# A change to a kernel

A Trainium2 kernel in raw Bass. Each change is traced through the code before it is run; then its result is given, and at the end why.

## The inputs

From the reference program:

~~~python
kernel_name = 'mk_macaron_d1_jaxref_r8_6294f9'
~~~

The reference program's inputs, by name, type and shape:

~~~text
L0_attn_u: float32 [2, 1024, 512]
L0_attn_Lambda_ri: float32 [64, 2]
L0_attn_p_ri: float32 [64, 2]
L0_attn_q_ri: float32 [64, 2]
L0_attn_Vc_ri: float32 [64, 64, 2]
L0_attn_Ct_ri: float32 [1, 64, 2]
L0_attn_Bp: float32 [64, 1]
L0_attn_D: float32 [1]
L0_attn_log_step: float32 [1]
L0_ffn_gate_q: int32 [1376, 512]
L0_ffn_gate_scale: float32 [1376]
L0_ffn_gate_A: float32 [512, 32]
L0_ffn_gate_B: float32 [32, 1376]
L0_ffn_up_q: int32 [1376, 512]
L0_ffn_up_scale: float32 [1376]
L0_ffn_up_A: float32 [512, 32]
L0_ffn_up_B: float32 [32, 1376]
L0_ffn_down_q: int32 [512, 1376]
L0_ffn_down_scale: float32 [512]
L0_ffn_down_A: float32 [1376, 32]
L0_ffn_down_B: float32 [32, 512]
~~~

## The kernel

This version passes the check below. Parts that the changes do not touch are left out, as marked.

~~~python
from contextlib import ExitStack
import concourse.bass as bass
from concourse import mybir
ALU = mybir.AluOpType
ACT = mybir.ActivationFunctionType
F32, F16, I32 = mybir.dt.float32, mybir.dt.float16, mybir.dt.int32
P = 128
Q_ZERO, Q_STEP, LR_SCALE, EPS = 7.5, 0.005, 0.02, 1e-5
Z_SCALE = 2.0 ** 11
A_SCALE = B_SCALE = 2.0 ** 8
P_SCALE = 2.0 ** 4
H_SCALE = 2.0 ** 2
LR_OUT = LR_SCALE / (P_SCALE * B_SCALE)
CHUNKS = [(0, 2), (2, 5), (5, 8), (8, 11)]
def s4_macaron(nc, x_d, state_d, step_d, gq_d, uq_d, dq_d, scales_d, ds_d, a_d, b_d, da_d, db_d,
               omega_d, opk_d, tab_d, out_d):
    T, H = x_d.shape
    I = gq_d.shape[1]
    R = b_d.shape[0] // 4
    NS = state_d.shape[0]
    KH = H // P
    M = -(-I // P)
    LAST = I - (M - 1) * P
    SUBS = T // P
    TILES = T // 512
    TS = 4
    L = H
    rows = [P] * (M - 1) + [LAST]
# ... lines 29 to 31 left out
    def uses(n, m):
        return n * (EVEN if m % 2 == 0 else ODD) + m // 2
    with ExitStack() as ctx:
        def sb(name, shape, dt=F32):
# ... lines 36 to 42 stand in the diff
        DQ = (M + 1) // 2
# ... lines 44 to 52 stand in the diff
        scales = sb("scales", [P, 2, M])
        d_scale = sb("d_scale", [P, H])
# ... lines 55 to 60 stand in the diff
        veps = sb("veps", [P, TS, 1])
        rstd = sb("rstd", [P, TS, 1])
        minus_half = sb("minus_half", [P, SUBS])
        c_stats = sb("c_stats", [P, 6])
        c_meanvar = sb("c_meanvar", [P, 2])
        c_nmean = sb("c_nmean", [P, SUBS])
        c_bias = sb("c_bias", [P, SUBS])
        c_veps = sb("c_veps", [P, SUBS])
        c_rstd = sb("c_rstd", [P, SUBS])
        zs = sb("zs", [P, 2, H])
        z16 = sb("z16", [P, TS, 2, H], F16)
        p_stack = sb("p_stack", [P, 2, 2, 4, R], F16)
        ident = sb("ident", [P, P])
        ident16 = sb("ident16", [P, P], F16)
        state = sb("state", [NS, 9 + 2 * NS])
        lam, pv, lv, bp, vct = (state[:, 0:2], state[:, 2:4],
                                state[:, 4:8].rearrange("n (i c) -> n i c", i=2),
                                state[:, 8:9], state[:, 9:9 + 2 * NS].rearrange("n (c m) -> n c m", c=2))
        step_in = sb("step_in", [P, 2])
        nlam = sb("nlam", [NS, 2])
        a_step = sb("a_step", [NS, 3])
        rr = sb("rr", [NS, 2, 2])
        omega_im = sb("omega_im", [NS, L])
        w1 = sb("w1", [NS, 8])
        w2 = sb("w2", [NS, 8])
        vt = sb("vt", [NS, 2, 2])
# ... lines 87 to 90 left out
        ones = sb("ones", [1, P])
        k_max = sb("k_max", [1, 1])
        k_scale = sb("k_scale", [P, 2])
# ... lines 94 to 114 left out
        silu, h32 = parts(work, [(P, 2, 512)] * 2)
        b_raw, a_raw = parts(work, [(P, 2, I), (P, KH, 2 * R)])
        da_raw, db_raw = parts(hT, [(P, M, R), (P, H)], start=raw_at)
        den, dsq, res = parts(dq_raw, [(NS, 2, L), (NS, 2, L), (NS, 2, L)])
        tab, omega_re = parts(gq_raw, [(P, 2, KH, L), (NS, 2, L)])
        phase, ptmp, toep, dtmp, dsum, czT_low = parts(
            uq_raw, [(P, 2, KH, P), (P, 2, P), (P, L), (P, 2, H), (P, H), (P, TS * H)])
        czs, = parts(uq_raw, [(P, 2, H)])
        cz16, toep16, czT_high = parts(gq_raw, [(P, TS * H), (P, L), (P, TS * H)])
        cz16 = cz16.bitcast(F16).rearrange("p (j a h) -> p j a h", j=TS, a=2)
        czT = [t.bitcast(F16).rearrange("p (j a k t) -> p j a k t", j=TS, a=2, k=KH)
               for t in (czT_low, czT_high)]
        toep16 = toep16.bitcast(F16).rearrange("p (a m) -> p a m", a=2)
# ... lines 128 to 136 left out
        s_kin = sem("s4_inputs_loaded")
# ... lines 138 to 144 left out
        s_dcast = sem("down_cast")
# ... lines 146 to 150 left out
        s_dhi = sem("low_rank_down_hi_ready")
        s_dw = sem("low_rank_down_ready")
        s_k = sem("dve_s4_step")
        s_kp = sem("pool_s4_step")
# ... lines 155 to 160 stand in the diff
        s_phase = sem("s4_phase_ready")
        s_toep = sem("s4_toeplitz_mm")
        s_tcopy = sem("s4_toeplitz_copied")
        s_masked = sem("s4_toeplitz_masked")
        s_max = sem("s4_toeplitz_max")
        s_maxmm = sem("s4_max_everywhere")
        s_split = sem("s4_toeplitz_split")
        class Ffn:
            def __init__(self):
                def s(what):
                    return sem(f"ffn_{what}")
                def two(what):
                    return [s(f"{what}_{b}") for b in range(2)]
                self.agg, self.var, self.rstd = s("ln_aggregated"), s("ln_var"), s("ln_rstd")
                self.zs, self.zhi, self.z16 = s("zs"), s("z_hi"), s("z16")
                self.tp0, self.xT0 = s("first_x_transposed"), s("first_xT_ready")
                self.xT = [s(f"xT_sub{j}_ready") for j in range(4)]
# ... lines 178 to 184 stand in the diff
                self.d_mm, self.d_read = two("d_mm"), two("d_read")
                self.dl_mm, self.dsum, self.x_out = s("dl_mm"), s("dsum"), s("x_updated")
        f = Ffn()
        c_agg, c_var, c_rs, c_nb = (sem("conv_aggregated"), sem("conv_var"), sem("conv_rstd"),
                                    sem("conv_bias"))
        c_zs, c_zhi = sem("conv_zs"), sem("conv_z_hi")
        c_z16, c_z16_rest = sem("conv_first_z16"), sem("conv_other_z16")
        c_zT = [sem(f"conv_zT_{j}_ready") for j in range(2 * TS)]
# ... lines 193 to 199 stand in the diff
        def after(eng, semaphore, count):
            if not isinstance(count, int) or count > 0:
                eng.wait_ge(semaphore, count)
        def p_bank(n, j):
            return bank[4 + j % 3] if isinstance(n, int) and n == 0 else bank[1]
# ... lines 205 to 209 left out
        block = ctx.enter_context(nc.Block())
# ... lines 211 to 213 left out
        def _(sp):
# ... lines 215 to 226 left out
            sp.dma_start(da_raw, da_d).then_inc(s_lrd, 16)
            sp.dma_start(db_raw, db_d).then_inc(s_lrd, 16)
            sp.dma_start(d_scale[:, :], ds_d.partition_broadcast(P)).then_inc(s_lrd, 16)
            sp.dma_start(dq_raw[:, :, :],
                         dq_d[0:DQ * P, :].rearrange("(m p) h -> p m h", p=P)).then_inc(s_dq[0], 16)
            sp.dma_start(state[:, :], state_d).then_inc(s_kin, 16)
            sp.dma_start(omega_im[:, :], omega_d[2, :].partition_broadcast(NS)).then_inc(s_kin, 16)
            sp.dma_start(opk[:, :, :], opk_d).then_inc(s_kin, 16)
            sp.dma_start(X[:, 2 * TS:SUBS, :], x_v[:, 2 * TS:SUBS, :]).then_inc(s_xrest[1], 16)
            sp.wait_ge(s_dcast, DQ)
            sp.dma_start(dq_raw[:, 0:M - 1 - DQ, :],
                         dq_d[DQ * P:(M - 1) * P, :].rearrange("(m p) h -> p m h", p=P)).then_inc(s_dq[1], 16)
            sp.dma_start(dq_raw[0:LAST, M - 1 - DQ, :], dq_d[(M - 1) * P:I, :]).then_inc(s_dq[1], 16)
            sp.wait_ge(s_gcast, len(CHUNKS))
            sp.dma_start(tab, tab_d.rearrange("c (k p) m -> p c k m", p=P)).then_inc(s_tab, 16)
            sp.dma_start(omega_re, omega_d[0:2, :].partition_broadcast(NS)).then_inc(s_tab, 16)
            def transpose(n, what, j):
                cols = slice(j * P, (j + 1) * P)
                if what == "x":
                    sp.wait_ge(f.z16, n * TS + j + 1)
                    sp.sem_inc(s_released, 1)
                    sp.dma_start(xT[:, :, :, cols].rearrange("p a k t -> p (a k) t"),
                                 z16[:, j, :, :].rearrange("p a h -> p (a h)"), transpose=True)\
                        .then_inc(f.xT[j], 16)
                else:
                    sp.wait_ge(f.p_stack, n * TS + j + 1)
                    sp.wait_ge(f.ul_mm, n * M)
                    sp.sem_inc(s_released, 1)
                    sp.dma_start(PT[:, :, cols], p_stack[:, j % 2, :, :, :].rearrange("p g a r -> p (g a r)"),
                                 transpose=True).then_inc(f.PT[j % 2], 16)
# ... lines 257 to 280 left out
            with sp.Fori(0, SUBS) as s:
                sp.wait_ge(f.x_out, s + (SUBS + 1))
                sp.dma_start(out_v[:, bass.ds(s, 1), :], X[:, bass.ds(s, 1), :]).then_inc(s_out, 16)
            sp.wait_ge(s_out, 16 * SUBS)
        @block.gpsimd
        def _(pool):
            pool.memset(minus_half[:, :], -0.5).then_inc(s_const, 1)
            pool.memset(ones[:, :], 1.0).then_inc(s_const, 1)
            pool.memset(ident[:, :], 0.0).then_inc(s_const, 1)
            pool.memset(ident16[:, :], 0.0).then_inc(s_const, 1)
# ... lines 291 to 308 left out
            def link(ins):
                steps[0] += 1
                ins.then_inc(s_kp, 1)
                pool.wait_ge(s_kp, steps[0])
            def s4_norms_real():
                pool.wait_ge(s_kin, 48)
# ... lines 315 to 317 left out
                link(pool.tensor_scalar(a_step[:, 1:2], a_step[:, 0:1], 2.0, None, ALU.mult))
                link(pool.tensor_tensor(a_step[:, 2:3], nlam[:, 0:1], a_step[:, 1:2], ALU.subtract))
                pool.tensor_scalar(den[:, 0, :], omega_re[:, 0, :], a_step[:, 1:2], None, ALU.mult)
                pool.tensor_scalar(dsq[:, 0, :], omega_re[:, 1, :], nlam[:, 0:1], None, ALU.mult)
                link(pool.tensor_scalar(dsq[:, 1, :], omega_im[:, :], lam[:, 1:2], None, ALU.mult))
                link(pool.tensor_tensor(den[:, 0, :], den[:, 0, :], dsq[:, 0, :], ALU.add))
                link(pool.tensor_tensor(den[:, 0, :], den[:, 0, :], dsq[:, 1, :], ALU.add))
            def s4_norms_imag():
                pool.tensor_scalar(den[:, 1, :], omega_im[:, :], a_step[:, 2:3], None, ALU.mult)
                link(pool.tensor_scalar(dsq[:, 1, :], omega_re[:, 1, :], nlam[:, 1:2], None, ALU.mult))
                link(pool.tensor_tensor(den[:, 1, :], den[:, 1, :], dsq[:, 1, :], ALU.add))
                pool.tensor_tensor(dsq[:, 0, :], den[:, 0, :], den[:, 0, :], ALU.mult)
                link(pool.tensor_tensor(dsq[:, 1, :], den[:, 1, :], den[:, 1, :], ALU.mult))
# ... lines 331 to 335 left out
            pool.tensor_scalar(ub_w[:, :], b_raw[:, 1, :], B_SCALE, 0.0, ALU.mult, ALU.add).then_inc(s_bhi[1], 1)
            for c in range(1, len(CHUNKS)):
                cast_gate(c)
            for m in range(M):
                if m == DQ:
# ... lines 341 to 347 stand in the diff
            tile_rstds(1, range(3, TS))
            s4_norms_imag()
            with pool.Fori(2, TILES) as n:
# ... lines 351 to 358 left out
            def conv_low(i):
                b, j = i % 2, i % TS
                pool.wait_ge(c_zhi, i + 1)
                pool.tensor_tensor(cz16[:, j, 1, :], czs[:, b, :], cz16[:, j, 0, :], ALU.subtract)\
                    .then_inc(c_z16_rest, 1)
            conv_rstds(0, slice(0, SUBS - TS))
            pool.wait_ge(s_tcopy, 1)
            pool.affine_select(out=toep[:, 0:P], in_=toep[:, 0:P], compare_op=ALU.is_ge, fill=0.0, base=0,
                               pattern=[[1, P]], channel_multiplier=-1).then_inc(s_masked, 1)
            for i in range(TS, SUBS):
                conv_low(i)
                if i == 2 * TS - 1:
                    conv_rstds(1, slice(SUBS - TS, SUBS))
                if i - TS - 1 in LN_STEP:
                    q = LN_STEP[i - TS - 1]
                    ln_rstd(SUBS + q, q)
            with pool.Fori(TILES + 1, 2 * TILES) as n:
                tile_rstds(n)
        @block.scalar
        def _(act):
# ... lines 379 to 382 left out
            nc.scalar.activation(a_step[:, 0:1], step_in[0:NS, 0:1], ACT.Exp, scale=-1.0).then_inc(s_exp, 1)
            def p_high(n, j):
                act.wait_ge(f.p_mm, n * TS + j + 1)
                if isinstance(n, int) and n * TS + j < TS + 2:
                    after(act, f.p_t0, n * TS + j - 1)
                else:
                    act.wait_ge(f.PT[j % 2], (n - 1) * 32 + j // 2 * 16)
                for slot, part in ((0, 0), (3, 0), (2, 1)):
                    last = nc.scalar.activation(
                        p_stack[:, j % 2, :, slot, :],
                        p_bank(n, j)[:, part * 2 * R:(part + 1) * 2 * R].rearrange("p (g r) -> p g r", g=2),
                        ACT.Copy, scale=P_SCALE / (Z_SCALE * A_SCALE))
                last.then_inc(f.p_hi, 1)
            def p_out(j):
                act.wait_ge(f.p_t0, j + 1)
# ... lines 398 to 408 stand in the diff
                                     bank[bank_t][:, :].bitcast(F16).rearrange("p (a k t) -> p a k t", a=2, k=KH),
                                     ACT.Copy).then_inc(f.xT0, 1)
            def scaled(acc, g, m):
                return nc.scalar.activation(acc, acc, ACT.Copy, scale=scales[0:rows[m], g, m:m + 1])
            def h_high(n, m):
                b, r = m % 2, rows[m]
                act.wait_ge(f.h[b], uses(n, m) + 1)
                nc.scalar.activation(hT[0:r, m, 0, :], h32[0:r, b, :], ACT.Copy, scale=H_SCALE * LR_OUT)\
                    .then_inc(f.hhi[b], 1)
            def gate_silu(n, m):
                b, r = m % 2, rows[m]
                act.wait_ge(f.gl_mm, n * M + m + 1)
                after(act, f.h[b], uses(n, m))
                nc.scalar.activation(silu[0:r, b, :], gate_bank[b][0:r, :], ACT.Silu, scale=LR_OUT)\
                    .then_inc(f.silu[b], 1)
            def tile(n, more, s4=False):
                for m in range(M):
                    b, r = m % 2, rows[m]
# ... lines 427 to 432 left out
                    if m:
                        h_high(n, m - 1)
                    if isinstance(n, int) and n == 0 and m in (0, 2, 4):
# ... lines 436 to 448 stand in the diff
                b, j = i % 2, i % TS
                act.wait_ge(c_nb, 1 + i // (SUBS - TS))
                if i >= 2:
                    wait_z16(act, i - 2)
                nc.scalar.activation(czs[:, b, :], X[:, i, :], ACT.Identity, bias=c_bias[:, i:i + 1],
                                     scale=c_rstd[:, i:i + 1]).then_inc(c_zs, 1)
                act.wait_ge(c_zs, i + 1)
                if i >= TS:
                    before = i - TS
                    act.wait_ge(c_zT[before % (2 * TS)], before // (2 * TS) * 16 + 16)
                nc.scalar.activation(cz16[:, j, 0, :], czs[:, b, :], ACT.Copy).then_inc(c_zhi, 1)
            def cast_up(c):
                act.wait_ge(s_q[c], 32)
                cols = slice(CHUNKS[c][0] * P, min(CHUNKS[c][1] * P, I))
                nc.scalar.activation(uw[:, :, cols], uq_raw[:, :, cols], ACT.Copy, bias=-Q_ZERO)\
# ... lines 464 to 468 left out
            nc.scalar.activation(gb_w[:, :], b_raw[:, 0, :], ACT.Copy, scale=B_SCALE).then_inc(s_bhi[0], 1)
# ... lines 470 to 491 left out
            with act.Fori(TILES + 1, 2 * TILES - 1) as n:
                tile(n, True)
            tile(2 * TILES - 1, False)
        @block.vector
        def _(dve):
# ... lines 497 to 504 left out
            def ln_apply(n, j, s):
                b, k = j % 2, n * TS + j
                after(dve, f.z16, k - 1)
                dve.wait_ge(f.rstd, k + 1)
                V.tensor_scalar(zs[:, b, :], at(s), meanvar[:, j, 0:1], rstd[:, j, :],
                                ALU.subtract, ALU.mult).then_inc(f.zs, 1)
                dve.wait_ge(f.zs, k + 1)
                if isinstance(n, int) and n == 1:
                    dve.wait_ge(f.tp0, j + 1)
                else:
                    after(dve, f.xT[j], (n - 1) * 16)
                V.tensor_copy(z16[:, j, 0, :], zs[:, b, :]).then_inc(f.zhi, 1)
                dve.wait_ge(f.zhi, k + 1)
                V.tensor_tensor(z16[:, j, 1, :], zs[:, b, :], z16[:, j, 0, :], ALU.subtract)\
                    .then_inc(f.z16, 1)
            def p_split(n, j):
                dve.wait_ge(f.p_hi, n * TS + j + 1)
                V.scalar_tensor_tensor(p_stack[:, j % 2, :, 1, :],
# ... lines 523 to 532 stand in the diff
                V.scalar_tensor_tensor(hT[0:r, m, 1, :], h32[0:r, b, :], H_SCALE * LR_OUT, hT[0:r, m, 0, :],
                                       ALU.mult, ALU.subtract).then_inc(f.hlo[b], 1)
            def down_read(n, j):
# ... lines 536 to 542 stand in the diff
                s = k - base * TS
# ... lines 544 to 550 stand in the diff
                if base == 0:
                    dve.drain()
                    V.bn_stats(c_stats[:, :], at(s))
                    dve.drain()
                    V.bn_aggr(c_meanvar[:, :], c_stats[:, :]).then_inc(c_agg, 1)
                    dve.wait_ge(c_agg, s + 1)
                    V.tensor_scalar(c_nmean[:, bass.ds(s, 1)], c_meanvar[:, 0:1], -1.0, None, ALU.mult)
                    V.tensor_scalar(c_veps[:, bass.ds(s, 1)], c_meanvar[:, 1:2], EPS, 1.0 / Z_SCALE ** 2,
                                    ALU.add, ALU.mult).then_inc(c_var, 1)
            def tile(n, base, more, s4=False):
                k0 = (n + 1) * TS
                x0 = k0 - base * TS
                for m in range(M):
                    b, r, k = m % 2, rows[m], uses(n, m)
                    dve.wait_ge(f.ul_mm, n * M + m + 1)
                    dve.wait_ge(f.silu[b], k + 1)
                    after(dve, f.hlo[b], k)
                    V.tensor_tensor(h32[0:r, b, :], silu[0:r, b, :], up_bank[b][0:r, :], ALU.mult)\
# ... lines 569 to 571 left out
                    if isinstance(n, int) and n == 0 and m == 1:
                        dve.wait_ge(s_xrest[0], 16)
                    if isinstance(n, int) and n == 0 and m == 2:
                        down_b()
                    if isinstance(n, int) and n == 0 and m == 4:
                        down_a()
                    if more and m in (1, 3, 6, 8):
                        j = (1, 3, 6, 8).index(m)
                        ln_stats(k0 + j, j, x0 + j)
                    if more and m in (5, 7):
                        j = (5, 7).index(m)
                        ln_apply(n + 1, j, x0 + j)
                    if s4:
# ... lines 585 to 591 left out
                            s4_roots()
                        if m in (6, 8):
                            s4_phase(m - 6, m - 4)
                h_low(n, M - 1)
# ... lines 596 to 613 stand in the diff
                    for i in range(TS):
                        conv_low(i)
                        if i == 1:
                            s4_split()
                if isinstance(n, int) and n == 0:
# ... lines 619 to 624 stand in the diff
                dve.wait_ge(s_lr, 16)
                V.tensor_scalar(a_w[:, :, 0:2 * R], a_raw, A_SCALE, None, ALU.mult).then_inc(s_ahi, 1)
                dve.wait_ge(s_ahi, 1)
                V.scalar_tensor_tensor(a_w[:, :, 2 * R:4 * R], a_raw, A_SCALE, a_w[:, :, 0:2 * R],
                                       ALU.mult, ALU.subtract).then_inc(s_aw, 1)
            def low_rank_b(g):
                w, last = (gb_w, ub_w)[g], slice(3 * R, 4 * R)
                dve.wait_ge(s_bhi[g], 1)
                V.scalar_tensor_tensor(w[last, :], b_raw[last, g, :], B_SCALE, w[last, :],
                                       ALU.mult, ALU.subtract).then_inc(s_bw, 1)
            def down_b():
                dve.wait_ge(s_lrd, 48)
                last = slice(3 * R, 4 * R)
                V.tensor_scalar(d_scale[:, :], d_scale[:, :], 0.5 * Q_STEP / H_SCALE, None, ALU.mult)
                V.tensor_scalar(db_w[:, :], db_raw, B_SCALE, None, ALU.mult).then_inc(s_dhi, 1)
                dve.wait_ge(s_dhi, 1)
# ... lines 641 to 651 stand in the diff
                steps[0] += 1
                ins.then_inc(s_k, 1)
                dve.wait_ge(s_k, steps[0])
# ... lines 655 to 661 stand in the diff
                    V.tensor_scalar(vt[:, 0, :], rr[:, 1, :], li, None, ALU.mult)
                    link(V.tensor_scalar(vt[:, 1, :], rr[:, 0, :], li, None, ALU.mult))
                    V.scalar_tensor_tensor(w1[:, 2 * i:2 * i + 2], rr[:, 0, :], lr, vt[:, 0, :],
                                           ALU.mult, ALU.add)
                    link(V.scalar_tensor_tensor(w1[:, 4 + 2 * i:6 + 2 * i], rr[:, 1, :], lr, vt[:, 1, :],
                                                ALU.mult, ALU.subtract))
                V.tensor_scalar(w2[:, 0:4], w1[:, 4:8], -1.0, None, ALU.mult)
                V.tensor_copy(w2[:, 4:8], w1[:, 0:4])
            def s4_inverse(half):
                dve.wait_ge(s_den, 1)
                cols = slice(half * L // 2, (half + 1) * L // 2)
# ... lines 673 to 678 left out
            def product(o, ar, ai, br, bi):
# ... lines 680 to 682 left out
                link(V.tensor_tensor(cw[:, 15, :], ai, br, ALU.mult))
                V.tensor_tensor(cw[:, o, :], cw[:, 12, :], cw[:, 13, :], ALU.subtract)
                link(V.tensor_tensor(cw[:, o + 1, :], cw[:, 14, :], cw[:, 15, :], ALU.add))
            def s4_sums():
                dve.wait_ge(s_cauchy, 1)
                link(V.tensor_copy(cs[:, :, :], bank[5][:, 0:8 * KH].rearrange("p (k c) -> p k c", c=8)))
# ... lines 689 to 691 left out
                link(V.tensor_scalar(cw[:, 4, :], cw[:, 4, :], 1.0, None, ALU.add))
            def s4_roots():
                V.tensor_tensor(cw[:, 6, :], cw[:, 4, :], cw[:, 4, :], ALU.mult)
                link(V.tensor_tensor(cw[:, 7, :], cw[:, 5, :], cw[:, 5, :], ALU.mult))
                link(V.tensor_tensor(cw[:, 6, :], cw[:, 6, :], cw[:, 7, :], ALU.add))
                link(V.reciprocal(cw[:, 7, :], cw[:, 6, :]))
                V.tensor_tensor(cw[:, 8, :], cw[:, 4, :], cw[:, 7, :], ALU.mult)
                link(V.scalar_tensor_tensor(cw[:, 9, :], cw[:, 5, :], -1.0, cw[:, 7, :],
                                            ALU.mult, ALU.mult))
                product(10, cw[:, 2, :], cw[:, 3, :], cw[:, 8, :], cw[:, 9, :])
                V.tensor_tensor(cw[:, 0, :], cs[:, :, 0], cw[:, 10, :], ALU.subtract)
                link(V.tensor_tensor(cw[:, 1, :], cs[:, :, 4], cw[:, 11, :], ALU.subtract))
                link(V.tensor_scalar(cw[:, 2:4, :], cw[:, 0:2, :], 2.0 / (L * Z_SCALE), None, ALU.mult))
            def s4_phase(k0, k1):
                dve.wait_ge(s_tab, 32)
                for k in range(k0, k1):
                    at_r, at_i = cw[:, 2, k:k + 1], cw[:, 3, k:k + 1]
                    cos, sin = tab[:, 0, k, 0:P], tab[:, 1, k, 0:P]
                    V.tensor_scalar(ptmp[:, 0, :], sin, at_i, None, ALU.mult)
                    link(V.tensor_scalar(ptmp[:, 1, :], cos, at_i, None, ALU.mult))
                    V.scalar_tensor_tensor(phase[:, 0, k, :], cos, at_r, ptmp[:, 0, :], ALU.mult, ALU.add)
                    link(V.scalar_tensor_tensor(phase[:, 1, k, :], sin, at_r, ptmp[:, 1, :],
                                                ALU.mult, ALU.subtract))
# ... lines 715 to 717 left out
            def s4_diagonal():
# ... lines 719 to 721 left out
                V.scalar_tensor_tensor(toep[:, 0:P], ident[:, :], d_col[:, :], toep[:, 0:P],
                                       ALU.mult, ALU.add).then_inc(s_masked, 1)
            def s4_maximum():
                dve.wait_ge(s_masked, 2)
                V.tensor_reduce(k_max[:, :], toep[0:1, :], mybir.AxisListType.X, ALU.max,
# ... lines 727 to 733 stand in the diff
                V.tensor_tensor(toep16[:, 1, :], toep[:, :], toep16[:, 0, :], ALU.subtract).then_inc(s_split, 1)
            def conv_low(i):
                b, j = i % 2, i % TS
                dve.wait_ge(c_zhi, i + 1)
                V.tensor_tensor(cz16[:, j, 1, :], czs[:, b, :], cz16[:, j, 0, :], ALU.subtract)\
                    .then_inc(c_z16, 1)
            def conv_add(i):
                j = i % TS
                dve.wait_ge(c_mm[j], i // TS + 1)
                V.scalar_tensor_tensor(X[:, i, :], c_bank[j][:, :], k_scale[:, 0:1], X[:, i, :],
                                       ALU.mult, ALU.add).then_inc(c_out[j], 1)
# ... lines 745 to 751 left out
            p_split(0, 0)
            low_rank_b(0)
            p_split(0, 1)
# ... lines 755 to 757 left out
            p_split(0, 2)
            p_split(0, 3)
# ... lines 760 to 762 left out
            with dve.Fori(1, TILES - 1) as n:
                tile(n, 0, True)
            tile(TILES - 1, 0, False, s4=True)
            for i in range(SUBS):
                if i in LN_STEP:
                    q = LN_STEP[i]
                    dve.wait_ge(c_out[q], 1)
# ... lines 770 to 775 left out
            for j in range(TS):
                dve.wait_ge(c_out[j], SUBS // TS)
            tile(TILES, TILES, True)
            with dve.Fori(TILES + 1, 2 * TILES - 1) as n:
                tile(n, TILES, True)
            tile(2 * TILES - 1, TILES, False)
        @block.tensor
        def _(pe):
            mm = nc.tensor.matmul
            def x_transpose(j, k, bank_t):
                pe.wait_ge(f.z16, k + 1)
                after(pe, f.xT0, k - 1)
                dst = bank[bank_t][:, :].bitcast(F16).rearrange("p (a k t) -> p a k t", a=2, k=KH)
                for a in range(2):
                    for c in range(KH):
                        last = nc.tensor.transpose(dst[:, a, c, :], z16[:, j, a, c * P:(c + 1) * P],
                                                   ident16[:, :])
                last.then_inc(f.tp0, 1)
            def p_product(n, j):
                if isinstance(n, int) and n == 0:
                    pe.wait_ge(f.xT0, j + 1)
                else:
                    pe.wait_ge(f.xT[j], n * 16)
                if not (isinstance(n, int) and n == 0 and j < 3):
                    pe.wait_ge(f.p_stack, j - 2 if isinstance(n, int) and n == 0 else n * TS + j)
                for c in range(KH):
                    for a in range(2):
                        last = mm(p_bank(n, j)[:, 0:4 * R], xT[:, a, c, j * P:(j + 1) * P], a_w[:, c, :],
                                  start=(c == 0 and a == 0), stop=(c == KH - 1 and a == 1))
                last.then_inc(f.p_mm, 1)
            def p_transpose(j):
                pe.wait_ge(f.p_stack, j + 1)
                after(pe, f.PT0, j)
                for g in range(2):
# ... lines 810 to 847 stand in the diff
                    w, dst, done = ((gw, gate_bank[b], f.g_mm), (uw, up_bank[b], f.u_mm))[g]
# ... lines 849 to 857 stand in the diff
                        for a in range(2):
                            last = mm(dst[0:r, :], w[:, c, cols], xT[:, a, c, :],
                                      start=(c == 0 and a == 0), stop=(c == KH - 1 and a == 1))
                    last.then_inc(done, 1)
                def low_rank(g, m):
                    b, r, cols = m % 2, rows[m], slice(m * P, m * P + rows[m])
                    w, dst, done = ((gb_w, gate_bank[b], f.gl_mm), (ub_w, up_bank[b], f.ul_mm))[g]
                    pe.wait_ge((f.tg, f.tu)[g][b], uses(n, m) + 1)
                    if m == 0 and g == 0:
                        if isinstance(n, int) and n == 0:
                            pe.wait_ge(f.PT0, TS)
                        else:
                            for b_pt in range(2):
                                pe.wait_ge(f.PT[b_pt], n * 32)
                    if isinstance(n, int) and n == 0 and m == 0:
                        pe.wait_ge(s_bw, g + 1)
                    mm(dst[0:r, :], w[:, cols], PT[:, g, :], start=False, stop=True,
                       skip_group_check=True).then_inc(done, 1)
                started = first and n == 0
                for m in range(M):
                    for g in range(2):
                        if not (started and m == 0):
                            product(g, m)
                        if m:
                            low_rank(g, m - 1)
                    if s4 and m == 2:
                        cauchy(n)
                if isinstance(n, int) and n == 0:
# ... lines 886 to 922 stand in the diff
                    last = mm(bank[5][:, cols], res[:, 1, k * P:(k + 1) * P], w2[:, :], start=False, stop=True)
                last.then_inc(s_cauchy, 1)
            def toeplitz(n):
# ... lines 926 to 943 stand in the diff
                        last = mm(c_bank[j][:, c * P:L], czT[i // TS % 2][:, j, a, c, :],
                                  toep16[:, t, 0:L - c * P],
                                  start=(c == 0 and a == 0 and t == 0), stop=(c == KH - 1 and t == 1))
                last.then_inc(c_mm[j], 1)
            pe.wait_ge(s_ident, 2)
            def first_products(j):
                pe.wait_ge(f.xT0, j + 1)
                cols = slice(j * P, (j + 1) * P)
                for g, w in enumerate((gw, uw)):
                    pe.wait_ge((s_gcast, s_ucast)[g], 1)
                    for c in range(KH):
                        for a in range(2):
                            last = mm(bank[g][:, cols], w[:, c, 0:P], xT[:, a, c, cols],
                                      start=(j == 0 and c == 0 and a == 0), stop=(c == KH - 1 and a == 1),
                                      skip_group_check=True)
                    if j == TS - 1:
                        last.then_inc((f.g_mm, f.u_mm)[g], 1)
# ... lines 961 to 967 left out
            p_product(0, 0)
            p_product(0, 1)
            p_transpose(0)
            first_products(2)
            p_product(0, 2)
            p_transpose(1)
            p_product(0, 3)
# ... lines 975 to 991 left out
def kernel(**inputs):
# ... lines 993 to 997 left out
    H = a["L0_attn_u"].shape[-1]
    I = a["L0_ffn_gate_q"].shape[0]
    M = -(-I // P)
# ... lines 1001 to 1015 left out
    tab = _np.stack([_np.cos(angle), _np.sin(angle)]).astype(_np.float32)
# ... lines 1017 to 1040 left out
~~~

## The check

Each version is built for the chip and then run in the instruction-level simulator with its race detector on. The run must end, and the outputs must be finite and agree with the reference within bounds. A version can fail by a data race, a semaphore race, a deadlock, NaN or inf, wrong values, a read of memory that it has not written, or a refusal by the build. The simulator fills memory that was never written with NaN and refuses most reads of bytes that still belong to an earlier tile.

## Change 1, to the kernel above

~~~diff
--- before.py
+++ after.py
@@ -36,7 +36,9 @@
             return ctx.enter_context(nc.sbuf_tensor(name, shape, dt))
         def sem(name):
             return ctx.enter_context(nc.semaphore(name))
-        bank = [ctx.enter_context(nc.psum_tensor(f"bank{i}", [P, 512], F32)) for i in range(8)]
+        bank = [ctx.enter_context(nc.psum_tensor(f"bank{i}", [P, 512], F32)) for i in range(4)]
+        down_acc = [ctx.enter_context(nc.psum_tensor(f"down_acc{b}", [P, 2, 512], F32)) for b in range(2)]
+        bank += [down_acc[b][:, h, :] for b in range(2) for h in range(2)]
         X = sb("X", [P, SUBS, H])
         gq_raw = sb("gq_raw", [P, KH, I], I32)
         uq_raw = sb("uq_raw", [P, KH, I], I32)
@@ -44,9 +46,10 @@
         dq_raw = sb("dq_raw", [P, DQ, H], I32)
         gw = sb("gw", [P, KH, I], F16)
         uw = sb("uw", [P, KH, I], F16)
-        dw = sb("dw", [P, M, H], F16)
+        HH = H // 2
+        HALF = HH + 2 * R
+        dw = sb("dw", [P, M, 2, HALF], F16)
         a_w = sb("a_w", [P, KH, 4 * R], F16)
-        da_w = sb("da_w", [P, M, 4, R], F16)
         gb_w = sb("gb_w", [P, I], F16)
         ub_w = sb("ub_w", [P, I], F16)
         db_w = sb("db_w", [P, H], F16)
@@ -55,6 +58,7 @@
         xT = sb("xT", [P, 2, KH, 512], F16)
         PT = sb("PT", [P, 2, 512], F16)
         PdT = sb("PdT", [P, 512], F16)
+        pd_stack = sb("pd_stack", [P, 2, 4, R], F16)
         hT = sb("hT", [P, M, 2, 512], F16)
         stats = sb("stats", [P, 6])
         meanvar = sb("meanvar", [P, TS, 2])
@@ -155,6 +159,7 @@
         s_den = sem("s4_norms_ready")
         s_inverse = sem("s4_inverses_ready")
         s_bmm = sem("s4_b_mm")
+        s_bread = sem("s4_b_copied")
         s_exp = sem("s4_step_exp")
         s_res = sem("s4_resolvents_ready")
         s_cauchy = sem("s4_cauchy_mm")
@@ -178,7 +183,8 @@
                 self.p_mm, self.p_hi, self.p_stack = s("p_mm"), s("p_hi"), s("p_stack")
                 self.p_t0, self.PT0 = s("first_p_transposed"), s("first_PT_ready")
                 self.PT = two("PT_ready")
-                self.pd_mm, self.pd_hi, self.pd_out = s("pd_mm"), s("pd_hi"), s("pd_ready")
+                self.pd_mm, self.pd_hi, self.pd_stack = s("pd_mm"), s("pd_hi"), s("pd_stack")
+                self.pd_t, self.pd_out = s("pd_transposed"), s("PdT_ready")
                 self.g_mm, self.gl_mm, self.u_mm, self.ul_mm = s("g_mm"), s("gl_mm"), s("u_mm"), s("ul_mm")
                 self.tg, self.tu = two("gate_scaled"), two("up_scaled")
                 self.silu, self.h, self.hhi, self.hlo = two("silu"), two("h"), two("hhi"), two("hlo")
@@ -193,7 +199,7 @@
         c_mm = [sem(f"conv_mm_{j}") for j in range(TS)]
         c_out = [sem(f"conv_out_{j}") for j in range(TS)]
         gate_bank, up_bank = (bank[0], bank[2]), (bank[1], bank[3])
-        c_bank = [bank[4], bank[5], bank[2], bank[3]]
+        c_bank = bank[4:8]
         AHEAD = TS + 2
         LN_STEP = {TS - 1 + 2 * q: q for q in range(TS)}
         P_STEP = {2 * TS + 2 * q: q for q in range(TS)}
@@ -341,7 +347,8 @@
                     tile_rstds(1, range(0, 2))
                 if m in (0, DQ):
                     pool.wait_ge(s_dq[m // DQ], 16 if m == 0 else 32)
-                pool.tensor_scalar(dw[0:rows[m], m, :], dq_raw[0:rows[m], m % DQ, :], -Q_ZERO, 1.0,
+                pool.tensor_scalar(dw[0:rows[m], m, :, 0:HH],
+                                   dq_raw[0:rows[m], m % DQ, :].rearrange("p (c h) -> p c h", c=2), -Q_ZERO, 1.0,
                                    ALU.add, ALU.mult).then_inc(s_dcast, 1)
             tile_rstds(1, range(2, 3))
             s4_norms_real()
@@ -398,11 +405,19 @@
                 nc.scalar.activation(PT[:, :, j * P:(j + 1) * P],
                                      bank[7][:, 0:P].bitcast(F16).rearrange("p (a t) -> p a t", a=2),
                                      ACT.Copy).then_inc(f.PT0, 1)
-            def pd_high(n):
-                act.wait_ge(f.pd_mm, n + 1)
-                after(act, f.dl_mm, n * TS)
-                nc.scalar.activation(PdT[:, :], bank[2][:, :], ACT.Copy,
-                                     scale=1.0 / (H_SCALE * A_SCALE)).then_inc(f.pd_hi, 1)
+            def pd_high(n, j):
+                k = n * TS + j
+                act.wait_ge(f.pd_mm, k + 1)
+                after(act, f.pd_t, k - 1)
+                for slot, col in ((0, 0), (3, 0), (2, R)):
+                    last = nc.scalar.activation(pd_stack[:, j % 2, slot, :], down_acc[j % 2][:, 0, HH + col:HH + col + R],
+                                                ACT.Copy, scale=1.0 / (H_SCALE * A_SCALE))
+                last.then_inc(f.pd_hi, 1)
+            def pd_copy(n, j):
+                act.wait_ge(f.pd_t, n * TS + j + 1)
+                after(act, f.dl_mm, n * TS + j)
+                nc.scalar.activation(PdT[:, j * P:(j + 1) * P], bank[3][:, 0:P // 2].bitcast(F16), ACT.Copy)\
+                    .then_inc(f.pd_out, 1)
             def x_out(j, k, bank_t):
                 act.wait_ge(f.tp0, k + 1)
                 nc.scalar.activation(xT[:, :, :, j * P:(j + 1) * P],
@@ -436,13 +451,15 @@
                         cast_up(1 + m // 2)
                 gate_silu(n, M - 1)
                 h_high(n, M - 1)
-                pd_high(n)
-                if more:
-                    for j in range(TS):
+                for j in range(TS):
+                    pd_high(n, j)
+                    pd_copy(n, j)
+                    if more:
                         p_high(n + 1, j)
+                    if s4 and j == 1:
+                        act.wait_ge(s_toep, 1)
+                        nc.scalar.activation(toep[:, :], bank[0][:, :], ACT.Copy).then_inc(s_tcopy, 1)
                 if s4:
-                    act.wait_ge(s_toep, 1)
-                    nc.scalar.activation(toep[:, :], bank[2][:, :], ACT.Copy).then_inc(s_tcopy, 1)
                     for i in range(AHEAD):
                         conv_norm(i)
             def conv_norm(i):
@@ -523,10 +540,11 @@
                                        p_bank(n, j)[:, 0:2 * R].rearrange("p (g r) -> p g r", g=2),
                                        P_SCALE / (Z_SCALE * A_SCALE), p_stack[:, j % 2, :, 0, :],
                                        ALU.mult, ALU.subtract).then_inc(f.p_stack, 1)
-            def pd_split(n):
-                dve.wait_ge(f.pd_hi, n + 1)
-                V.scalar_tensor_tensor(PdT[R:2 * R, :], bank[2][R:2 * R, :], 1.0 / (H_SCALE * A_SCALE),
-                                       PdT[R:2 * R, :], ALU.mult, ALU.subtract).then_inc(f.pd_out, 1)
+            def pd_split(n, j):
+                dve.wait_ge(f.pd_hi, n * TS + j + 1)
+                V.scalar_tensor_tensor(pd_stack[:, j % 2, 1, :], down_acc[j % 2][:, 0, HH:HH + R],
+                                       1.0 / (H_SCALE * A_SCALE), pd_stack[:, j % 2, 0, :],
+                                       ALU.mult, ALU.subtract).then_inc(f.pd_stack, 1)
             def h_low(n, m):
                 b, r = m % 2, rows[m]
                 dve.wait_ge(f.hhi[b], uses(n, m) + 1)
@@ -536,7 +554,8 @@
                 b, k = j % 2, n * TS + j
                 dve.wait_ge(f.d_mm[b], n * 2 + j // 2 + 1)
                 after(dve, f.dsum, k - 1)
-                V.tensor_tensor(dtmp[:, b, :], bank[4 + b][:, :], d_scale[:, :], ALU.mult)\
+                V.tensor_tensor(dtmp[:, b, :].rearrange("p (c h) -> p c h", c=2), down_acc[b][:, :, 0:HH],
+                                d_scale[:, :].rearrange("p (c h) -> p c h", c=2), ALU.mult)\
                     .then_inc(f.d_read[b], 1)
             def down_add(n, j, base):
                 b, k = j % 2, n * TS + j
@@ -544,7 +563,7 @@
                 dve.wait_ge(f.dl_mm, k + 1)
                 after(dve, f.x_out, k)
                 dve.wait_ge(f.d_read[b], n * 2 + j // 2 + 1)
-                V.scalar_tensor_tensor(dsum[:, :], bank[6][:, :], 0.5 * LR_SCALE / B_SCALE,
+                V.scalar_tensor_tensor(dsum[:, :], bank[2][:, :], 0.5 * LR_SCALE / B_SCALE,
                                        dtmp[:, b, :], ALU.mult, ALU.add).then_inc(f.dsum, 1)
                 dve.wait_ge(f.dsum, k + 1)
                 V.tensor_tensor(at(s), at(s), dsum[:, :], ALU.add).then_inc(f.x_out, 1)
@@ -596,18 +615,12 @@
                 if more:
                     for j in (2, 3):
                         ln_apply(n + 1, j, x0 + j)
-                pd_split(n)
-                if more:
-                    p_split(n + 1, 0)
-                    p_split(n + 1, 1)
-                down_read(n, 0)
-                if more:
-                    p_split(n + 1, 2)
-                down_add(n, 0, base)
-                if more:
-                    p_split(n + 1, 3)
-                down_read(n, 1)
-                down_add(n, 1, base)
+                for j in (0, 1):
+                    pd_split(n, j)
+                    if more:
+                        p_split(n + 1, j)
+                    down_read(n, j)
+                    down_add(n, j, base)
                 if s4:
                     s4_diagonal()
                     s4_maximum()
@@ -619,6 +632,9 @@
                     s4_vectors()
                     s4_inverse(0)
                 for j in (2, 3):
+                    pd_split(n, j)
+                    if more:
+                        p_split(n + 1, j)
                     down_read(n, j)
                     down_add(n, j, base)
             def low_rank_a():
@@ -641,11 +657,9 @@
                 V.scalar_tensor_tensor(db_w[last, :], db_raw[last, :], B_SCALE, db_w[last, :],
                                        ALU.mult, ALU.subtract)
             def down_a():
-                for slot in (0, 1, 3):
-                    hi = V.tensor_scalar(da_w[:, :, slot, :], da_raw, A_SCALE, None, ALU.mult)
-                hi.then_inc(s_dhi, 1)
+                V.tensor_scalar(dw[:, :, 0, HH:HH + R], da_raw, A_SCALE, None, ALU.mult).then_inc(s_dhi, 1)
                 dve.wait_ge(s_dhi, 2)
-                V.scalar_tensor_tensor(da_w[:, :, 2, :], da_raw, A_SCALE, da_w[:, :, 0, :],
+                V.scalar_tensor_tensor(dw[:, :, 0, HH + R:HALF], da_raw, A_SCALE, dw[:, :, 0, HH:HH + R],
                                        ALU.mult, ALU.subtract).then_inc(s_dw, 1)
             steps = [0]
             def link(ins):
@@ -655,7 +669,7 @@
             def s4_vectors():
                 dve.wait_ge(s_kin, 48)
                 dve.wait_ge(s_bmm, 1)
-                V.tensor_copy(rr[:, :, 0], bank[7][0:NS, 0:2])
+                V.tensor_copy(rr[:, :, 0], bank[0][0:NS, 0:2]).then_inc(s_bread, 1)
                 link(V.tensor_copy(rr[:, :, 1], pv))
                 for i in range(2):
                     lr, li = lv[:, i, 0:1], lv[:, i, 1:2]
@@ -727,7 +741,7 @@
                                 apply_absolute_value=True).then_inc(s_max, 1)
             def s4_split():
                 dve.wait_ge(s_maxmm, 1)
-                link(V.tensor_scalar(k_scale[:, 0:1], bank[3][:, 0:1], 1e-30, 2.0 ** -13, ALU.max, ALU.mult))
+                link(V.tensor_scalar(k_scale[:, 0:1], bank[1][:, 0:1], 1e-30, 2.0 ** -13, ALU.max, ALU.mult))
                 link(V.reciprocal(k_scale[:, 1:2], k_scale[:, 0:1]))
                 link(V.tensor_scalar(toep[:, :], toep[:, :], k_scale[:, 1:2], None, ALU.mult))
                 link(V.tensor_copy(toep16[:, 0, :], toep[:, :]))
@@ -810,38 +824,37 @@
                     last = nc.tensor.transpose(bank[7][:, g * P // 2:(g + 1) * P // 2].bitcast(F16),
                                                p_stack[:, j % 2, g, :, :].rearrange("p a r -> p (a r)"), ident16[:, :])
                 last.then_inc(f.p_t0, 1)
-            def pd_product(n, half):
-                if half == 0:
-                    pe.wait_ge(f.silu[M % 2], uses(n, M - 2) + 1)
-                    pe.wait_ge(f.hlo[0], uses(n, M - 3) + 1)
-                    pe.wait_ge(f.hlo[1], uses(n, M - 4) + 1)
-                for m in (range(0, DQ), range(DQ, M))[half]:
-                    if m >= M - 2:
-                        pe.wait_ge(f.hlo[m % 2], uses(n, m) + 1)
+            def h_ready(n, m):
+                if m in (0, 1):
+                    pe.wait_ge(f.hlo[m], uses(n, M - 3 - m) + 1)
+                if m >= M - 2:
+                    pe.wait_ge(f.hlo[m % 2], uses(n, m) + 1)
+            def down_pass(n, j, c, blocks):
+                b, width = j % 2, (HALF, HH)[c]
+                if c == 0 and blocks[0] == 0:
+                    after(pe, f.d_read[b], n * 2 + j // 2)
+                for m in blocks:
+                    if j == 0 and c == 0:
+                        h_ready(n, m)
+                        if isinstance(n, int) and n == 0:
+                            pe.wait_ge(s_dcast, m + 1)
                     for a in range(2):
-                        last = mm(bank[2][:, :], da_w[0:rows[m], m, :, :].rearrange("p a r -> p (a r)"),
-                                  hT[0:rows[m], m, a, :], start=(m == 0 and a == 0),
+                        last = mm(down_acc[b][:, c, 0:width], hT[0:rows[m], m, a, j * P:(j + 1) * P],
+                                  dw[0:rows[m], m, c, 0:width], start=(m == 0 and a == 0),
                                   stop=(m == M - 1 and a == 1))
-                if half:
-                    last.then_inc(f.pd_mm, 1)
+                if blocks[-1] == M - 1:
+                    last.then_inc((f.pd_mm, f.d_mm[b])[c], 1)
+            def pd_transpose(n, j):
+                pe.wait_ge(f.pd_stack, n * TS + j + 1)
+                after(pe, f.pd_out, n * TS + j)
+                nc.tensor.transpose(bank[3][:, 0:P // 2].bitcast(F16),
+                                    pd_stack[:, j % 2, :, :].rearrange("p a r -> p (a r)"), ident16[:, :])\
+                    .then_inc(f.pd_t, 1)
             def down_low(n, j):
-                pe.wait_ge(f.pd_out, n + 1)
+                pe.wait_ge(f.pd_out, n * TS + j + 1)
                 after(pe, f.dsum, n * TS + j)
-                mm(bank[6][:, :], PdT[:, j * P:(j + 1) * P], db_w[:, :], start=True, stop=True)\
+                mm(bank[2][:, :], PdT[:, j * P:(j + 1) * P], db_w[:, :], start=True, stop=True)\
                     .then_inc(f.dl_mm, 1)
-            def down_half(n, j, half):
-                b = j % 2
-                if half == 0:
-                    after(pe, f.d_read[b], n * 2 + j // 2)
-                for m in (range(0, DQ), range(DQ, M))[half]:
-                    if j == 0 and isinstance(n, int) and n == 0:
-                        pe.wait_ge(s_dcast, m + 1)
-                    for a in range(2):
-                        last = mm(bank[4 + b][:, :], hT[0:rows[m], m, a, j * P:(j + 1) * P],
-                                  dw[0:rows[m], m, :], start=(m == 0 and a == 0),
-                                  stop=(m == M - 1 and a == 1))
-                if half:
-                    last.then_inc(f.d_mm[b], 1)
             def tile(n, more, s4=False, first=False):
                 def product(g, m):
                     b, r, cols = m % 2, rows[m], slice(m * P, m * P + rows[m])
@@ -849,9 +862,10 @@
                     after(pe, (f.silu, f.h)[g][b], uses(n, m))
                     if m == 0 and g == 1:
                         pe.wait_ge(f.p_stack, n * TS + TS)
-                    if first and m == 1 and g == 0 and n != 0:
-                        for out_read in c_out:
-                            pe.wait_ge(out_read, SUBS // TS)
+                    if m == 0 and g == 0 and not (isinstance(n, int) and n == 0):
+                        pe.wait_ge(s_bread, 1)
+                    if m == 1 and g == 0:
+                        after(pe, f.dsum, n * TS)
                     if isinstance(n, int) and n == 0:
                         pe.wait_ge((s_gcast, s_ucast)[g], 1 + sum(m >= m1 for _, m1 in CHUNKS))
                     for c in range(KH):
@@ -886,37 +900,32 @@
                     pe.wait_ge(s_dw, 1)
                     pe.wait_ge(s_kin, 48)
                     for c in range(2):
-                        last = mm(bank[7][0:NS, c:c + 1], vct[:, c, :], bp, start=True, stop=True)
+                        last = mm(bank[0][0:NS, c:c + 1], vct[:, c, :], bp, start=True, stop=True)
                     last.then_inc(s_bmm, 1)
-                pd_product(n, 0)
-                for g in range(2):
-                    low_rank(g, M - 1)
-                down_half(n, 0, 0)
-                pd_product(n, 1)
-                if more:
-                    p_product(n + 1, 0)
-                if more:
-                    p_product(n + 1, 1)
-                down_half(n, 0, 1)
-                down_low(n, 0)
-                down_half(n, 1, 0)
-                if more:
-                    p_product(n + 1, 2)
-                if s4:
-                    toeplitz(n)
-                down_half(n, 1, 1)
-                down_low(n, 1)
-                if more:
-                    p_product(n + 1, 3)
-                for j in (2, 3):
-                    down_half(n, j, 0)
-                    down_half(n, j, 1)
+                if first and n != 0:
+                    for out_read in c_out:
+                        pe.wait_ge(out_read, SUBS // TS)
+                EARLY = range(0, M - 2)
+                LATE = range(M - 2, M)
+                for j in range(TS):
+                    down_pass(n, j, 0, EARLY)
+                    if j == 0:
+                        for g in range(2):
+                            low_rank(g, M - 1)
+                    down_pass(n, j, 0, LATE)
+                    if more:
+                        p_product(n + 1, j)
+                    if s4 and j == 1:
+                        toeplitz(n)
+                    down_pass(n, j, 1, EARLY)
+                    pd_transpose(n, j)
+                    down_pass(n, j, 1, LATE)
                     down_low(n, j)
                     if s4 and j == 2:
                         toeplitz_max()
             def cauchy(n):
                 pe.wait_ge(s_res, 1)
-                pe.wait_ge(f.d_read[1], n * 2)
+                pe.wait_ge(f.d_read[0], n * 2)
                 for k in range(KH):
                     cols = slice(8 * k, 8 * k + 8)
                     mm(bank[5][:, cols], res[:, 0, k * P:(k + 1) * P], w1[:, :], start=True, stop=False)
@@ -926,18 +935,18 @@
                 pe.wait_ge(s_phase, 1)
                 for k in range(KH):
                     for c in range(2):
-                        last = mm(bank[2][:, :], phase[:, c, k, :], tab[:, c, k, :],
+                        last = mm(bank[0][:, :], phase[:, c, k, :], tab[:, c, k, :],
                                   start=(k == 0 and c == 0), stop=(k == KH - 1 and c == 1))
                 last.then_inc(s_toep, 1)
             def toeplitz_max():
                 pe.wait_ge(s_const, 4)
                 pe.wait_ge(s_max, 1)
-                mm(bank[3][:, 0:1], ones[:, :], k_max[:, :], start=True, stop=True).then_inc(s_maxmm, 1)
+                mm(bank[1][:, 0:1], ones[:, :], k_max[:, :], start=True, stop=True).then_inc(s_maxmm, 1)
             def conv_product(i):
                 j = i % TS
                 pe.wait_ge(c_zT[i % (2 * TS)], i // (2 * TS) * 16 + 16)
-                if i < 2:
-                    pe.wait_ge(f.d_read[i], 2 * TILES)
+                if i < TS:
+                    pe.wait_ge(f.d_read[i // 2], 2 * TILES)
                 after(pe, c_out[j], i // TS)
                 for c in range(KH):
                     for a, t in (0, 0), (1, 0), (0, 1):
~~~

### Trace

1. Hunks in order.
   - PSUM: four single banks plus `down_acc0/1` of `[P, 2, 512]`; `bank[4..7]` become views of their halves.
   - SBUF: `dw` becomes `[P, M, 2, HALF]`, `da_w` goes, `pd_stack` is added.
   - Semaphores: `s_bread`, `pd_stack`, `pd_t` are added; `pd_mm`, `pd_hi`, `pd_out` now count per subtile.
   - `c_bank` becomes banks 4 to 7.
   - Pool writes `dw[..., 0:HH]` in two halves.
   - ACT: `pd_high(n, j)` and `pd_copy`; the Toeplitz copy now reads bank 0.
   - DVE: `pd_split(n, j)`; `down_read` over two banks; `down_add` from bank 2; tail order; `down_a` into `dw`; `s4_vectors` reads bank 0 and increments `s_bread`; `s4_split` reads bank 1.
   - PE: `h_ready`, `down_pass`, `pd_transpose`, `down_low` into bank 2, new waits in `product`; the small B product goes to bank 0; new tail; `cauchy` waits `d_read[0]`; Toeplitz goes to bank 0 and its maximum to bank 1; new `conv_product` wait.

2. Sizes. `p_stack` rearranged to `(a r)` is transposed into all 128 partitions of `bank[7]`, so R = 32. L = H and a bank holds 512, so H = 512, HH = 256, HALF = 320. `CHUNKS` ends at 11, and the `hlo[m]`/`M - 3 - m` pairing needs M odd, so M = 11. Per partition, `dw` takes 11·640·2 = 14080 bytes; the old `dw` plus `da_w` took 11264 + 2816 = 14080. `pd_stack` adds 512 bytes. The total cannot be formed, and growth is small.

3. Does any matmul output cross a bank? Pass 0 writes 320 fp32 columns at the start of one half, pass 1 writes 256 in the other half; each is within its 512. The DVE read of both halves is a PSUM read with one PSUM input, since `d_scale` is in SBUF. Legal.

4. Are the new `dw` columns written before use? `down_a` writes `HH:HH+R` (high) and `HH+R:HALF` (scaled minus high). PE waits `s_dw` >= 1 at n = 0 before the first `down_pass`. `s_dhi` reaches 1 from `down_b` and 2 from `down_a`, matching the wait. Pool's halves are covered by `s_dcast` m+1 in pass 0 of j = 0. Closed.

5. Does the stack match `db_w`? Slots 0 and 3 hold the high part of h·a_hi, slot 1 its residual, slot 2 h·a_lo. `db_w` has its low part in rows 3R:4R only, which meets slot 3. The algebra holds.

6. Slot reuse of `pd_stack`: for k = 2, `after(act, f.pd_t, 1)` waits until transpose 0 is done; for k = 5 it waits for `pd_t` 4, which is transpose 3. DVE's slot 1 write follows `pd_hi`, thus the same wait. Bank 3 reuse: `pd_transpose` waits `pd_out` k before rewriting. Bank 2: `down_low` waits `dsum` k. Both orders are present.

7. `down_acc[b]` reuse: j = 2 at n = 0 waits `d_read[0]` >= 1; j = 0 at n = 3 waits `d_read[0]` >= 6, three tiles of two. ACT's reads precede `pd_hi`, then `pd_split`, then `down_read`. Meanwhile PE's pass 1 is in the other bank, so no collision there.

8. `h_ready` with M = 11: m = 0 waits `hlo[0]` for block 8, m = 1 waits `hlo[1]` for block 7, m = 9 and 10 wait for their own. All blocks are covered. The removed `silu[1]` wait guarded bank 2; that bank's new writer `down_low` comes after `pd_out`, which ACT posts after `gate_silu` of block 10. `p_product(n+1, 0)` into bank 1 follows `hlo[0]` of block 10, hence after `h` read it.

9. Can the tails lock? PE j = 0: pass 0, `p_product`, pass 1 EARLY, then `pd_stack` 1. ACT: `pd_high`, `pd_copy`, `p_high`. DVE: `pd_split`, `p_split`, `down_read`, `down_add`. Each wait is met by an instruction that precedes any wait back. In the s4 tile, Toeplitz is issued in j = 1 before the transpose ACT needs, and ACT waits `s_toep` only after `pd_copy(n, 1)`. No cycle appears in the printed lines.

10. The B product moved from bank 7 to bank 0. Who owns bank 0 at that point? At n = 0 the block loop ends with m = 10: `product(0, 10)`, `low_rank(0, 9)`, `product(1, 10)`, `low_rank(1, 9)`. For m = 10, b = 0, and `gate_bank = (bank[0], bank[2])`, so bank 0 holds gate block 10. `low_rank(0, 10)` has not been issued; it comes after `down_pass(n, 0, 0, EARLY)`. Directly after the loop stand
   `pe.wait_ge(s_dw, 1)`, `pe.wait_ge(s_kin, 48)` and
   `mm(bank[0][0:NS, c:c + 1], vct[:, c, :], bp, start=True, stop=True)`.

11. Does a wait order this with ACT? `scaled` rewrites the gate accumulator in place: `activation(acc, acc, ACT.Copy, scale=...)`, and `low_rank` later waits `f.tg[b]` for it. For block 10 that is `tg[0]` at `uses(0, 10) + 1`. Before the B matmul PE has waited only for `tg[1]` and `tu[1]` of block 9. `s_dw` comes from DVE at m = 4 and `s_kin` from DMAs; neither follows ACT's scaling of block 10. ACT's call lines are left out, but the definition and the `tg` wait show the access. So PE writes bank 0, from partition 0, columns 0 and 1, while ACT may be reading and writing the same bytes, with nothing ordering them. It is also a bank collision: the Trainium skill's PSUM page says two engines in the same bank and quadrant at once raise an error rather than being arbitrated.

12. Does `s_bread` close it? It is waited only in `product` with m = 0, g = 0 at n other than literal 0. That protects the next tile's write, not the live block 10 accumulator or `low_rank(0, 10)`.

13. Values fail too. `start=True` replaces gate sums and clears the written-bits of bank 0 in the quadrants touched. `low_rank(0, 10)` with `start=False` then overwrites there instead of adding, so the scaled gate product is lost. Later, `s4_vectors` copies `bank[0][0:NS, 0:2]` after j = 1, when `low_rank(0, 10)` has already overwritten the B result. The state vectors are therefore wrong as well.

14. Remaining places. `cauchy` in bank 5 waits `d_read[0]` n·2, all reads of that pair. Toeplitz in bank 0 and the maximum in bank 1 come after `hlo[0]` of block 10, so silu and `h` have read those banks. `product` m = 1 waits `dsum` n·TS, which also follows ACT's bank 3 read through `dl_mm`. `conv_product` waits both `d_read` at 2·TILES. These close.

15. Weighing: the bank 0 clash at n = 0 is unordered on every schedule, and precedes any output comparison. Wrong values would follow even if it went unflagged. The race detector should report the B matmul against ACT's in-place scaling first, with wrong values as the second possibility.

Verdict before the run: it fails with a data race (chance of passing: 3 in 100).

### Result

The version failed with a data race.

~~~text
PsumBankConflict: PSUM bank conflict (core 0): Activation READ(bank0) and the earlier PE WRITE(bank0) both use PSUM bank 0, partitions 0-31, and nothing orders them: the earlier instruction is PE instruction #318 and engine Activation is only synchronized with PE instructions through #306.
Prior Instruction I-3680 :  PE Matmult out=[dt.float32@bank0_set+1:[[512, 64], [1, 1]]] in=[dt.float32@state_set+8:[[137, 64], [1, 1]], dt.float32@state_set+73:[[137, 64], [1, 64]]] start_tensor_calc=True stop_tensor_calc=True tile_size=(64, 64) tile_position=(0, 0)  update:S[s4_b_mm]++1
Current Instruction I-601 : ACT Activation wait:S[ffn_g_mm]>=11 out=[dt.float32@bank0_set:[[512, 96], [1, 512]]] in=[dt.float32@bank0_set:[[512, 96], [1, 512]], 0, dt.float32@scales_set+10:[[22, 96], [1, 1]], 0] func=ActivationFunctionType.Copy  update:S[ffn_gate_scaled_0]++1
~~~

## Trying a fix

Steps 10 to 13 found it: PE #318, the `s_bmm` write, precedes ACT's bank 0 scaling, known only through #306. Place B after block 10's `hlo[0]` wait. Step 9 missed a deadlock: DVE `conv_low(0)` waits `c_zhi`, but ACT's `pd_copy(n, 2)` first needs DVE's later `pd_split(n, 2)`.

~~~diff
--- before.py
+++ after.py
@@ -625,8 +625,4 @@
                     s4_diagonal()
                     s4_maximum()
-                    for i in range(TS):
-                        conv_low(i)
-                        if i == 1:
-                            s4_split()
                 if isinstance(n, int) and n == 0:
                     s4_vectors()
@@ -638,4 +634,9 @@
                     down_read(n, j)
                     down_add(n, j, base)
+                if s4:
+                    for i in range(TS):
+                        conv_low(i)
+                        if i == 1:
+                            s4_split()
             def low_rank_a():
                 dve.wait_ge(s_lr, 16)
@@ -899,8 +900,4 @@
                 if isinstance(n, int) and n == 0:
                     pe.wait_ge(s_dw, 1)
-                    pe.wait_ge(s_kin, 48)
-                    for c in range(2):
-                        last = mm(bank[0][0:NS, c:c + 1], vct[:, c, :], bp, start=True, stop=True)
-                    last.then_inc(s_bmm, 1)
                 if first and n != 0:
                     for out_read in c_out:
@@ -914,4 +911,9 @@
                             low_rank(g, M - 1)
                     down_pass(n, j, 0, LATE)
+                    if isinstance(n, int) and n == 0 and j == 0:
+                        pe.wait_ge(s_kin, 48)
+                        for c in range(2):
+                            last = mm(bank[0][0:NS, c:c + 1], vct[:, c, :], bp, start=True, stop=True)
+                        last.then_inc(s_bmm, 1)
                     if more:
                         p_product(n + 1, j)
~~~

Block 10's `hlo[0]` follows its scaling, low-rank product, silu and `h`, so bank 0 is free for B; `s_bread` guards it until the next tile. Moving `conv_low` and `s4_split` behind the last down additions lets ACT reach `conv_norm` and PE reach `toeplitz_max`, while `s4_maximum` stays early. No count or space changes. The left-out SP order and a further hidden bank conflict remain the risk, and they weigh less than the two closed faults. Chance of passing: 80 in 100.

The patched version passed the check.

The run confirms that no data race or deadlock is left in the simulator; the patched version was not run on a chip. The patch cures the bank 0 fault. The moved `conv_low` and `s4_split` hunk was not run alone, so the cycle it removes rests on the code. It gives up the place of `conv_low` and `s4_split` ahead of subtiles 2 and 3.

## Why change 1 failed

The deciding rule is the check's demand for an order between two engines on one bank and its partitions. The Trainium skill's PSUM page supports it: simultaneous access there raises an error, and a matmul that starts a group clears the bank's written-bits in the touched quadrants. Before the change B went to bank 7, whose `p_transpose` results ACT had read before the `f.PT0` wait.

A chip would be harmed: gate sums are lost in partitions 0 to 63, and `low_rank(0, 10)` overwrites the B result in column 0 and adds onto it in column 1 (not run).

The second fault, read from the code and shown by no run, has its own rule: no engine may wait for a count whose producer needs an instruction queued behind that wait. `s4_split` closed such a cycle too: it waits `s_maxmm`, while `toeplitz_max` followed `down_low(n, 2)`, which needs `pd_split(n, 2)`.

The trace in hindsight. The trace's verdict, a data race, was right. Steps 10 and 11 decided it; step 11 rested partly on ACT's left-out call, which the message confirms.

Step 9, "No cycle appears in the printed lines", is false: the s4 tile's tail holds the two cycles named above. The failing version stopped at the race, so neither was seen in a run. The patched version puts `conv_low` and `s4_split` behind the last `down_add` and passed.

Step 13, "then overwrites there instead of adding", is too broad. The second B matmul sets column 1's bits again, so column 1 adds; column 0 and the other columns overwrite in quadrants 0 and 1. For the same reason "had already overwritten the B result" holds only in column 0; the result is wrong in both columns.

To carry over. When a small product moves to another PSUM bank, list that bank's live accumulator at the new issue point, with its in-place rescaling and late `start=False` matmul, and find the wait that ends each. When one tail step becomes a loop over subtiles on three engines, walk the special tile's extra calls through every engine's new order for cycles.
